# A change to a kernel

A Trainium2 kernel in raw Bass. Each change is traced through the code before it is run; then its result is given, and at the end why.

## The inputs

From the reference program:

~~~python
kernel_name = 'mk_decoder_postln_d2_seqx_r8_03e50f'
~~~

The reference program's inputs, by name, type and shape:

~~~text
x: float32 [128, 64, 128]
ctx_1024: float32 [128, 64, 128]
mask_Bx1xS2_if1: int32 [128, 1, 64]
L0_attn_Wq: float32 [128, 128]
L0_attn_Wk: float32 [128, 128]
L0_attn_Wv: float32 [256, 128]
L0_attn_Wg: float32 [256, 128]
L0_attn_Wgk1: float32 [32, 128]
L0_attn_Wgk2: float32 [128, 32]
L0_attn_bgk2: float32 [128]
L0_attn_Wout: float32 [128, 256]
L0_attn_rms_w: float32 [64]
L0_xattn_Wq: float32 [128, 128]
L0_xattn_bq: float32 [128]
L0_xattn_Wk: float32 [128, 128]
L0_xattn_bk: float32 [128]
L0_xattn_Wo: float32 [128, 128]
L0_xattn_bo: float32 [128]
L0_ffn_w_gate: float32 [512, 128]
L0_ffn_w_up: float32 [512, 128]
L0_ffn_w_down: float32 [128, 512]
L1_attn_W_attn: float32 [128, 384]
L1_attn_b_attn: float32 [384]
L1_attn_W_proj: float32 [128, 128]
L1_attn_b_proj: float32 [128]
L1_attn_temperature: float32 [1]
L1_xattn_Wq: float32 [128, 128]
L1_xattn_Wk: float32 [128, 128]
L1_xattn_Wv: float32 [128, 128]
L1_xattn_Wo: float32 [128, 128]
L1_ffn_base_w: float32 [128, 128]
L1_ffn_base_b: float32 [128]
L1_ffn_lora_A: float32 [128, 8]
L1_ffn_lora_B: float32 [8, 8, 128]
L1_ffn_router_w: float32 [8, 128]
L1_ffn_router_b: float32 [8]
~~~

## The kernel

This version passes the check below. Parts that the changes do not touch are left out, as marked.

~~~python
from contextlib import ExitStack
import numpy as np
import concourse.bass as bass
from concourse import mybir
SUBLAYERS = 6
NSEQ, SEQ, D = 128, 64, 128
P = 128
TILE = 2 * SEQ
NT = NSEQ * SEQ // TILE
G = 4
NG = NT // G
GW = G * TILE
# ... lines 13 to 16 left out
INNER = 512
E, R = 8, 8
LN_EPS = 1e-5
ROUND = float(1.5 * 2 ** 23)
HALF_OFFSET = 1536.0
ROUND_HALF = ROUND + 0x6400 + 512
# ... lines 23 to 33 left out
    return t[(t // m) % 2 == 1], t[(t // m) % 2 == 0], m
def constants():
    c = {}
    c["ident"] = np.eye(P, dtype=np.float32)
    w = np.zeros((P, LEVELS, 2, SEQ), np.float32)
    mask = np.zeros((P, LEVELS, SEQ), np.int32)
    for level in range(LEVELS):
        up, low, m = level_tokens(level)
        for i, t in enumerate(up):
            mid = t // m * m - 1
            w[mid + 1:t + 1, level, 0, i] = 1 / 32
            mask[mid + 1 - m:mid + 1, level, i] = 1
        for i, t in enumerate(low):
            mid = t // m * m + m - 1
            w[t + 1:mid + 1, level, 1, i] = 1 / 32
    c["decay_sums"] = w.reshape(P, -1)
    c["node_mask"] = mask.reshape(P, -1)
    c["gla_heads"] = (np.arange(P)[:, None] // GDK == np.arange(GH)[None, :]).astype(np.float32)
    c["octet_heads"] = ((np.arange(P)[:, None] // HD) % OH == np.arange(OH)[None, :]).astype(np.float32)
    q = np.arange(TILE) % SEQ
    left = np.zeros((P, TILE), np.float32)
    right = np.zeros((P, H, SEQ), np.float32)
    left[q, np.arange(TILE)] = 1
    k = np.arange(SEQ)
    right[:SEQ] = np.where(k[None, None, :] > k[:, None, None], NEG, 0)
    start = 2.0 ** -0.5
    slopes = np.array([start * start ** i for i in range(H)], np.float32)
    def part(a):
        return (a.view(np.uint32) & np.uint32(0xffff0000)).view(np.float32)
    rest, rest_k = slopes, slopes[:, None] * k[None, :].astype(np.float32)
    for n in range(3):
        cut, cut_k = part(rest), part(rest_k)
        rest, rest_k = rest - cut, rest_k - cut_k
        left[SEQ + n] = 1
        right[SEQ + n] = cut_k
        left[SEQ + 3 + n] = q
        right[SEQ + 3 + n] = -cut[:, None]
    c["alibi_left"] = left
    c["alibi_right"] = right.reshape(P, -1)
    return c
def back(g, p, t, k):
    groups, t = (t - k) // G, (t - k) % G
    g, p = g + groups, (p + groups) % 2
    if isinstance(g, int) and not 0 <= g < NG:
        return None
    return g, p, t
def drive(eng, early, halves, lag, peel=2):
    if not isinstance(halves, tuple):
        halves = (halves,)
    for part in range(G * len(halves)):
        early(0, 0, part)
    def group(g, p, last=False):
        for t in range(G):
            for i, half in enumerate(halves):
                half(g, p, t)
                if not last:
                    early(g + 1, 1 - p, t * len(halves) + i)
    for g in range(peel):
        group(g, g % 2)
    with eng.Fori(peel // 2, NG // 2 - 1) as j:
        group(2 * j, 0)
        group(2 * j + 1, 1)
    group(NG - 2, 0)
    group(NG - 1, 1, last=True)
    for n in range(lag):
        for half in halves:
            half(NG + n // G, n // G % 2, n % G)
# ... lines 101 to 106 stand in the diff
            self.sems[n] = self.nc.alloc_semaphore(name=f"{self.tag}_{n}")
    def clear(self):
        self.nc.clear_and_free_semaphores(list(self.sems.values()))
        self.nc.all_engine_barrier()
    def __getitem__(self, name):
        return self.sems[name]
    def await_tile(self, eng, name, g, t):
        eng.wait_ge(self.sems[name], g * G + (t + 1))
    def await_nth(self, eng, name, g, n, per):
        eng.wait_ge(self.sems[name], g * per + n)
    def free_tile(self, eng, name, g, t):
        if not (isinstance(g, int) and g < 2):
            eng.wait_ge(self.sems[name], (g - 2) * G + (t + 1))
    def free_group(self, eng, name, g, per, turn=2):
        if not (isinstance(g, int) and g < turn):
            eng.wait_ge(self.sems[name], (g - turn) * per + per)
    def free_last(self, eng, name, g, t, k):
        if isinstance(g, int) and g * G + t < k:
            return
# ... lines 126 to 131 stand in the diff
    return sh.xs[:, bass.ds(g * GW + t * TILE, n * TILE)]
def vector_norm_tile(nc, eng, sh, b, c, g, p, t, out_ps):
    c.await_tile(eng, "out_done", g, t)
    if t == 0:
        c.free_group(eng, "norm", g, 1, turn=2)
    nc.vector.tensor_tensor(b.h[:, p, t, :], out_ps[:, t * D:(t + 1) * D], tokens(sh, g, t, 1), ALU.add) \
        .then_inc(c["h"], 1)
    vector_stats(nc, eng, b, c, g, p, t)
def vector_stats(nc, eng, b, c, g, p, t):
    c.await_tile(eng, "h", g, t)
    nc.vector.bn_stats(b.stats[:, p, t, :], b.h[:, p, t, :]).then_inc(c["stats"], 1)
def vector_moments(nc, eng, b, c, g, p):
    st = b.stats[:, p, :, :]
    half = D // 2
    c.await_tile(eng, "stats", g, G - 1)
    nc.vector.tensor_tensor(b.dm[:, :], st[:, :, 1], st[:, :, 4], ALU.subtract).then_inc(c["moments"], 1)
    nc.vector.tensor_tensor(b.sm[:, :], st[:, :, 1], st[:, :, 4], ALU.add).then_inc(c["moments"], 1)
    nc.vector.tensor_tensor(b.sv[:, :], st[:, :, 2], st[:, :, 5], ALU.add).then_inc(c["moments"], 1)
    c.await_nth(eng, "moments", g, 3, 7)
    nc.vector.tensor_tensor(b.dm2[:, :], b.dm[:, :], b.dm[:, :], ALU.mult).then_inc(c["moments"], 1)
    nc.vector.tensor_scalar(b.mean[:, p, :], b.sm[:, :], 0.5, None, ALU.mult).then_inc(c["moments"], 1)
    c.await_nth(eng, "moments", g, 5, 7)
    nc.vector.scalar_tensor_tensor(b.vn[:, :], b.dm2[:, :], half / 2.0, b.sv[:, :], ALU.mult, ALU.add) \
        .then_inc(c["moments"], 1)
    c.await_nth(eng, "moments", g, 6, 7)
    nc.vector.tensor_scalar(b.ve[:, p, :], b.vn[:, :], 1.0 / D, LN_EPS, ALU.mult, ALU.add) \
        .then_inc(c["moments"], 1)
def scalar_norm_group(nc, eng, sh, b, c, g, p):
    c.await_nth(eng, "moments", g, 7, 7)
    nc.scalar.activation(b.lnv[:, p, :], b.ve[:, p, :], ACT.Ln).then_inc(c["lnv"], 1)
    c.await_nth(eng, "lnv", g, 1, 1)
    c.free_group(eng, "newton", g, 4)
    nc.scalar.activation(b.rs0[:, p, :], b.lnv[:, p, :], ACT.Exp, scale=-0.5).then_inc(c["rs0"], 1)
def vector_norm_group(nc, eng, sh, b, c, g, p):
    c.await_nth(eng, "rs0", g, 1, 1)
    y = b.rs0[:, p, :]
    nc.vector.tensor_tensor(b.n1[:, :], y, y, ALU.mult).then_inc(c["newton"], 1)
    c.await_nth(eng, "newton", g, 1, 4)
    nc.vector.tensor_tensor(b.n2[:, :], b.ve[:, p, :], b.n1[:, :], ALU.mult).then_inc(c["newton"], 1)
    c.await_nth(eng, "newton", g, 2, 4)
    nc.vector.tensor_scalar(b.n3[:, :], b.n2[:, :], -0.5, 1.5, ALU.mult, ALU.add).then_inc(c["newton"], 1)
    c.await_nth(eng, "newton", g, 3, 4)
    nc.vector.tensor_tensor(b.rstd[:, p, :], b.n3[:, :], y, ALU.mult).then_inc(c["newton"], 1)
    c.await_nth(eng, "newton", g, 4, 4)
    for t in range(G):
        last = nc.vector.tensor_scalar(tokens(sh, g, t, 1), b.h[:, p, t, :], b.mean[:, p, t:t + 1],
                                       b.rstd[:, p, t:t + 1], ALU.subtract, ALU.mult)
    last.then_inc(c["norm"], 1)
def pool_fetch(nc, eng, sh, b, c, g, p, bias=None):
    c.free_group(eng, "xT_done", g, 1)
    nc.gpsimd.tensor_copy(b.xg[:, p, :], tokens(sh, g)).then_inc(c["xg"], 1)
    if bias is not None:
        x = tokens(sh, g).rearrange("q (t d) -> q t d", d=D)
        nc.gpsimd.tensor_tensor(x, x, bias.unsqueeze(1).to_broadcast([P, G, D]), ALU.add) \
            .then_inc(c["xr"], 1)
def tensor_xT(nc, eng, sh, b, c, g, p, bank):
    c.await_nth(eng, "xg", g, 1, 1)
    for t in range(G):
        last = nc.tensor.transpose(bank[:, t * TILE:(t + 1) * TILE],
                                   b.xg[:, p, t * D:(t + 1) * D], sh.ident[:, :])
    last.then_inc(c["xT_done"], 1)
def scalar_xT(nc, eng, b, c, g, p, bank):
    c.await_nth(eng, "xT_done", g, 1, 1)
    nc.scalar.activation(b.xT[:, p, :], bank[:, :], ACT.Copy).then_inc(c["xT"], 1)
def common_buffers(sb, b):
    b.xg = sb("xg", [P, 2, GW], F32)
    b.xT = sb("xT", [P, 2, GW], F32)
# ... lines 199 to 203 left out
    b.rstd = sb("rstd", [P, 2, G], F32)
# ... lines 205 to 209 left out
COMMON_SEMS = ("xg", "xr", "xT_done", "xT", "out_done", "h", "stats", "moments", "lnv", "rs0", "newton", "norm")
def attention(nc, sh, kind, a):
# ... lines 212 to 214 left out
    with ExitStack() as ctx:
        b = Shared()
        def sb(name, shape, dt):
            return ctx.enter_context(nc.sbuf_tensor(f"{kind}_{name}", shape, dt))
# ... lines 219 to 239 left out
        cT = sb("cT", [P, 2, GW], F32)
# ... lines 241 to 255 left out
        S = [bank("S0"), bank("S1")]
# ... lines 257 to 261 left out
        c.new(*COMMON_SEMS, "weights", "prep", "zeros", "ctx0", "ctx1", "proj", "seq_op", "flat", "head_op",
# ... lines 263 to 269 left out
        if not masked:
# ... lines 271 to 273 left out
            loads += [(bv[:, :], a["bv"].rearrange("(a n) -> a n", a=1).to_broadcast([P, D])),
                      (bo[:, :], a["bo"].rearrange("(a n) -> a n", a=1).to_broadcast([P, D]))]
        if causal:
            loads += [(bias_left_f[:, :], sh.dram["alibi_left"]), (bias_right_f[:, :], sh.dram["alibi_right"]),
                      (temp[:, :], a["temperature"].rearrange("(a n) -> a n", a=1).to_broadcast([P, 1]))]
# ... lines 279 to 283 left out
        def _(sp):
            for dst, src in loads:
                sp.dma_start(dst, src).then_inc(c["weights"], 16)
            if not causal:
                def load(g, p):
                    c.free_group(sp, "v_done", g, 1)
                    sp.dma_start(cT[:, p, :], ctxT[:, bass.ds(g * GW, GW)]).then_inc(c[f"ctx{p}"], 16)
# ... lines 291 to 296 left out
        def _(pool):
# ... lines 298 to 307 left out
            def early(g, p, part):
                if part == 0:
                    pool_fetch(nc, pool, sh, b, c, g, p, None if masked else bo[:, :])
                if part == 3:
                    c.await_nth(pool, "flat", g, 1, 1)
                    c.free_group(pool, "scores", g, 2 * G)
                    for o_ in range(2):
                        nc.gpsimd.tensor_tensor(by_head[:, p, :, o_, 0, :], flat[:, p, o_, :, :],
                                                heads[:, 0:1].unsqueeze(1).to_broadcast([P, G, SEQ]),
# ... lines 317 to 322 left out
            def halve(g, p, t):
                if over_q and (n := back(g, p, t, 1)):
# ... lines 325 to 328 left out
                    nc.gpsimd.tensor_tensor(pair_sums[:, tt % 2, :].rearrange("q (h k) -> q h k", h=H),
                                            ev[:, :, 0, :], ev[:, :, 1, :], ALU.add).then_inc(c["paired"], 1)
            def rest(g, p, t):
                pass
            drive(pool, early, (halve, rest), 1, peel=4)
        @block.tensor
        def _(pe):
# ... lines 336 to 345 left out
            def early(g, p, part):
# ... lines 347 to 372 left out
            def scores(g, p, t):
                c.await_nth(pe, "head_op", g, OH + 1, OH + 1)
                c.await_nth(pe, "seq_op", g, 1, 1)
                for oc in range(2):
# ... lines 377 to 386 left out
                    if masked:
                        nc.tensor.matmul(S[oc][:, :].rearrange("q (h k) -> q h k", k=SEQ), bias_left[0:2, :],
                                         mask_b[:, bass.ds(g * G + t, 1), :].to_broadcast([2, OH, SEQ]),
# ... lines 390 to 443 left out
            drive(pe, early, (first, second), 3, peel=4)
        @block.scalar
        def _(act):
# ... lines 447 to 450 left out
            def evacuate(bank_, seq_split, p, bias, scale, name):
                for oc in range(2):
                    src = bank_[:, oc * 256:(oc + 1) * 256].rearrange("q (t k) -> q t k", k=SEQ)
                    if seq_split:
                        for s in range(2):
                            r = slice(s * SEQ, (s + 1) * SEQ)
                            last = nc.scalar.activation(by_seq[r, p, oc, :, s, :], src[r], ACT.Identity,
                                                        bias=bias[r, oc:oc + 1] if bias is not None else 0.0,
                                                        scale=scale[r, :] if scale is not None else 1.0)
                    else:
                        last = nc.scalar.activation(flat[:, p, oc, :, :], src, ACT.Identity,
                                                    bias=bias[:, oc:oc + 1] if bias is not None else 0.0,
                                                    scale=scale[:, :] if scale is not None else 1.0)
                last.then_inc(c[name], 1)
            def early(g, p, part):
# ... lines 466 to 507 left out
            drive(act, early, (first, second), 5, peel=4)
        @block.vector
        def _(dve):
# ... lines 511 to 518 left out
            elif masked:
                nc.vector.memset(qscale[:, :], float(1 / np.sqrt(8.0))).then_inc(c["rinv"], 1)
                nc.vector.tensor_copy(bias_left[0:2, :].rearrange("s (r k) -> s r k", k=SEQ),
                                      sh.ident[0:2, 0:2].unsqueeze(2).to_broadcast([2, 2, SEQ])) \
# ... lines 523 to 536 left out
            def early(g, p, part):
                if part == 4:
                    c.await_nth(dve, "v_done", g, 1, 1)
                    if over_q:
                        c.free_tile(dve, "vnorm", g, G - 1)
                        nc.vector.tensor_tensor(
                            vtok[:, p, :, :], EB[:, :].rearrange("q (t d) -> q t d", d=D),
                            bv[:, :].unsqueeze(1).to_broadcast([P, G, D]), ALU.add).then_inc(c["v"], 1)
                    else:
                        c.free_tile(dve, "pv", g, G - 1)
                        for half in range(2):
# ... lines 548 to 552 left out
                            else:
                                last = nc.vector.tensor_tensor(
                                    dst, src,
                                    bv[r, half * SEQ:(half + 1) * SEQ].rearrange("q (n c) -> q n c", c=HD)
                                    .unsqueeze(1).to_broadcast([SEQ, 2 * G, OH, HD]), ALU.add)
                        last.then_inc(c["v"], 1)
            def softmax_in(g, p, t):
                pp = t % 2
                for oc in range(2):
# ... lines 562 to 567 left out
                    nc.vector.tensor_tensor(
                        pe_in[:, pp, oc * 512:(oc + 1) * 512].rearrange("q (h k) -> q h k", k=SEQ), sv,
                        m.unsqueeze(2).to_broadcast([P, OH, SEQ]), ALU.subtract).then_inc(c["sub"], 1)
            def scale_values(g, p, t):
                pp = t % 2
                c.await_tile(dve, "paired", g, t)
                nc.vector.tensor_reduce(sums[:, pp, :], pair_sums[:, pp, :].rearrange("q (h k) -> q h k", h=H),
                                        X, ALU.add).then_inc(c["sums"], 1)
# ... lines 576 to 580 left out
                for s in range(2):
                    r = slice(s * SEQ, (s + 1) * SEQ)
                    last = nc.vector.tensor_tensor(
                        vnorm[r, pp, :, s, :].rearrange("q n (f c) -> q n f c", c=HD),
                        vtok[r, p, t, :].rearrange("q (n f c) -> q n f c", f=2, c=HD),
                        rinv[r, pp, :].rearrange("q (n f) -> q n f", f=2).unsqueeze(3)
                        .to_broadcast([SEQ, OH, 2, HD]), ALU.mult)
                last.then_inc(c["vnorm"], 1)
            def gather(g, p, t):
# ... lines 590 to 599 left out
                else:
# ... lines 601 to 606 left out
                    for s in range(2):
                        r = slice(s * SEQ, (s + 1) * SEQ)
                        last = nc.vector.tensor_tensor(
                            o[r, pp, :].rearrange("q (h c) -> q h c", c=HD), ov[r, s, :, 0:HD],
                            rinv[r, pp, :].unsqueeze(2).to_broadcast([SEQ, H, HD]), ALU.mult)
                last.then_inc(c["o"], 1)
            def first(g, p, t):
                if n := back(g, p, t, 3):
                    gather(*n)
                if n := back(g, p, t, 4):
                    gg, p2, tt = n
                    if tt == 0:
                        c.await_nth(dve, "xg" if masked else "xr", gg, 1, 1)
# ... lines 620 to 629 left out
            drive(dve, early, (first, second), 5, peel=4)
def gated_linear_attention(nc, sh, a):
    with ExitStack() as ctx:
        b = Shared()
        def sb(name, shape, dt=F32):
            return ctx.enter_context(nc.sbuf_tensor(f"gla_{name}", shape, dt))
# ... lines 636 to 638 left out
        VW = GH * GDV
# ... lines 640 to 649 left out
        held = sb("held", [P, 1])
        qT, kT, qk = (sb(n, [P, GW]) for n in ("qT", "kT", "qk"))
        qh = sb("qh", [P, GH, GW])
        h1 = sb("h1", [GDK + 1, GW])
        za, ze, zl = (sb(n, [P, GW]) for n in ("za", "ze", "zl"))
        g_ = sb("g_", [P, GW])
        vg = sb("vg", [P, 2, G, 2 * VW])
        sg, gate = sb("sg", [P, G, VW]), sb("gate", [P, 2, G, VW])
        ex = sb("ex", [P, LEVELS, 2, G * SEQ])
        up = sb("up", [P, LEVELS, GH, G * SEQ])
        low = sb("low", [P, LEVELS, GW])
# ... lines 661 to 673 left out
        c.new(*COMMON_SEMS, "weights", "zeros", "prep", "qk_done", "qkT", "qk", "h1_done", "h1", "z_done", "za",
              "ze", "zl", "g", "vg_done", "vg", "sg", "gate", "ex_done", "ex", "up", "low",
# ... lines 676 to 704 left out
        def _(pool):
# ... lines 706 to 712 left out
            def early(g, p, part):
# ... lines 714 to 728 left out
            def first(g, p, t):
                if n := back(g, p, t, 0):
# ... lines 731 to 733 left out
                    nc.gpsimd.tensor_tensor(
                        vd[:, tt % 2, :].rearrange("q (h e) -> q h e", h=GH),
                        vg[:, pp, tt, 0:VW].rearrange("q (h e) -> q h e", h=GH),
                        dg[:, pp, tt * GH:(tt + 1) * GH].unsqueeze(2).to_broadcast([P, GH, GDV]), ALU.mult) \
# ... lines 738 to 752 left out
            drive(pool, early, (first, second), 3, peel=4)
        @block.tensor
        def _(pe):
# ... lines 756 to 758 left out
            def early(g, p, part):
# ... lines 760 to 861 left out
            drive(pe, early, (first, second), 8, peel=4)
        @block.scalar
        def _(act):
            nc.scalar.preload_act_table_set("natural_log_exp_and_others")
            act.wait_ge(c["zeros"], ZEROS)
            def early(g, p, part):
# ... lines 868 to 886 left out
                if part == 3:
# ... lines 888 to 890 left out
                    nc.scalar.activation(ze[:, :], za[:, :], ACT.Exp, scale=-1.0).then_inc(c["ze"], 1)
                    c.await_nth(act, "ze", g, 1, 1)
                    c.free_group(act, "g", g, 1, turn=1)
                    nc.scalar.activation(zl[:, :], ze[:, :], ACT.Ln, bias=1.0).then_inc(c["zl"], 1)
# ... lines 895 to 914 left out
                if part == 7:
                    c.await_nth(act, "vg", g, G, G)
                    c.free_group(act, "gate", g, 1, turn=1)
                    nc.scalar.activation(sg[:, :, :], vg[:, p, :, VW:], ACT.Tanh, scale=0.5).then_inc(c["sg"], 1)
                    nc.scalar.preload_act_table_set("natural_log_exp_and_others")
            def first(g, p, t):
                if (n := back(g, p, t, 3)) and n[2] == G - 1:
# ... lines 922 to 925 left out
                    nc.scalar.activation(r0[:, :], lns[:, :], ACT.Exp, scale=-0.5).then_inc(c["r_exp"], 1)
# ... lines 927 to 933 left out
            drive(act, early, (first, lambda g, p, t: None), 9, peel=4)
        @block.vector
        def _(dve):
# ... lines 937 to 940 left out
            def early(g, p, part):
# ... lines 942 to 946 left out
                if part in (6, 7):
# ... lines 948 to 951 left out
                    for level in range(LEVELS):
                        m = SEQ >> (level + 1)
                        nc.vector.tensor_tensor(
                            up[:, level, :, es].rearrange("q h (n m) -> q h n m", m=m),
                            paired(ex[:, level, 0, es], level).unsqueeze(1).to_broadcast([P, GH, 2 * SEQ // m, m]),
                            qh[:, :, qs].rearrange("q h (n f m) -> q h n f m", f=2, m=m)[:, :, :, 1, :],
                            ALU.mult).then_inc(c["up"], 1)
                if part == 7:
                    c.await_nth(dve, "sg", g, 1, 1)
                    c.free_group(dve, "yg", g, 1)
                    nc.vector.scalar_tensor_tensor(gate[:, p, :, :], sg[:, :, :], 1.0, vg[:, p, :, VW:],
                                                   ALU.add, ALU.mult).then_inc(c["gate"], 1)
            def place(g, p, t):
                c.free_last(dve, "o_done", g, t, 2)
                for level in range(LEVELS):
# ... lines 967 to 969 left out
                    pause(dve, held)
                    nc.vector.copy_predicated(
                        at[:, t % 2, :, :].rearrange("q h (n f m) -> q h n f m", f=2, m=m)[:, :, :, 1, :],
                        paired(node[:, level, :], level).unsqueeze(1).to_broadcast([P, GH, SEQ // m, m]),
                        GP[(PAIRS * t + i) % 4][:, level % 2 * 256:(level % 2 + 1) * 256]
                        .rearrange("q (h n m) -> q h n m", h=GH, m=m)).then_inc(c["at"], 1)
            def add_diagonal(g, p, t):
                c.await_tile(dve, "o_done", g, t)
                c.await_tile(dve, "vd", g, t)
                c.free_group(dve, "y", g, 1) if t == 0 else None
                nc.vector.tensor_tensor(o[:, p, t, :], OB[:, 0:VW], vd[:, t % 2, :], ALU.add).then_inc(c["o"], 1)
            def sum_squares(g, p, t):
                c.await_tile(dve, "sq", g, t)
                nc.vector.tensor_reduce(ss[:, p, t * GH:(t + 1) * GH],
                                        sq[:, t % 2, :].rearrange("q (h e) -> q h e", h=GH), X, ALU.add) \
                    .then_inc(c["ss"], 1)
            def first(g, p, t):
                if n := back(g, p, t, 0):
                    place(*n)
            def second(g, p, t):
                if n := back(g, p, t, 1):
                    add_diagonal(*n)
                if n := back(g, p, t, 2):
                    sum_squares(*n)
                if (n := back(g, p, t, 2)) and n[2] == G - 1:
                    gg, pp, _ = n
                    c.await_tile(dve, "ss", gg, G - 1)
                    nc.vector.tensor_scalar(sse[:, :], ss[:, pp, :], 1.0 / GDV, LN_EPS, ALU.mult, ALU.add) \
                        .then_inc(c["r"], 1)
                if (n := back(g, p, t, 3)) and n[2] == G - 1:
                    gg, pp, _ = n
                    c.await_nth(dve, "r_exp", gg, 1, 1)
                    nc.vector.tensor_tensor(r1[:, :], r0[:, :], r0[:, :], ALU.mult).then_inc(c["r"], 1)
                    c.await_nth(dve, "r", gg, 2, 5)
                    nc.vector.tensor_tensor(r2[:, :], r1[:, :], sse[:, :], ALU.mult).then_inc(c["r"], 1)
                    c.await_nth(dve, "r", gg, 3, 5)
                    nc.vector.tensor_scalar(r3[:, :], r2[:, :], -0.5, 1.5, ALU.mult, ALU.add).then_inc(c["r"], 1)
                    c.await_nth(dve, "r", gg, 4, 5)
                    nc.vector.tensor_tensor(rs[:, :], r3[:, :], r0[:, :], ALU.mult).then_inc(c["r"], 1)
                    c.await_nth(dve, "r", gg, 5, 5)
                    c.free_group(dve, "yg", gg, 1, turn=1)
                    nc.vector.tensor_tensor(
                        y[:, :, :].rearrange("q t (h e) -> q (t h) e", h=GH),
                        o[:, pp, :, :].rearrange("q t (h e) -> q (t h) e", h=GH),
                        rs[:, :].unsqueeze(2).to_broadcast([P, G * GH, GDV]), ALU.mult).then_inc(c["y"], 1)
                if n := back(g, p, t, 8):
                    gg, pp, tt = n
                    if tt == 0:
                        c.await_nth(dve, "xg", gg, 1, 1)
                    vector_norm_tile(nc, dve, sh, b, c, gg, pp, tt, OUT)
                    if tt == G - 1:
                        vector_moments(nc, dve, b, c, gg, pp)
                if (n := back(g, p, t, 9)) and n[2] == G - 1:
                    vector_norm_group(nc, dve, sh, b, c, n[0], n[1])
            drive(dve, early, (first, second), 9, peel=4)
def quantised_ffn(nc, sh, a):
    with ExitStack() as ctx:
        b = Shared()
        def sb(name, shape, dt=F32):
            return ctx.enter_context(nc.sbuf_tensor(f"ffn_{name}", shape, dt))
        def bank(name, dt=F32):
            return ctx.enter_context(nc.psum_tensor(f"ffn_{name}", [P, 512 if dt == F32 else 1024], dt))
        b.h = sb("h", [P, 2, G, D])
        b.stats = sb("stats", [P, 2, G, 6])
        b.mv = sb("mv", [P, 2, G, 2])
        b.ve, b.rstd, b.shift, b.nshift = (sb(n, [P, 2, G]) for n in ("ve", "rstd", "shift", "nshift"))
        neg_half = sb("neg_half", [P, G])
        NCH = INNER // P
        w = [sb(f"w{i}", [P, INNER]) for i in range(3)]
        wr = [sb(f"wr{i}", [P, INNER]) for i in range(3)]
        wi = [sb(f"wi{i}", [P, INNER], BF16) for i in range(3)]
        wabs, wmean, wscale = sb("wabs", [P, 3]), sb("wmean", [P, 3]), sb("wscale", [P, 3])
        up_down, floor_up = sb("up_down", [P, 1]), sb("floor_up", [P, 1])
        ones = sb("ones", [P, P])
        ident = sb("ident", [P, P], F16)
# ... lines 1045 to 1051 stand in the diff
        hr = sb("hr", [P, 2, INNER])
        hqT = sb("hqT", [P, 2, INNER], BF16)
        GB, UB = [bank("G0"), bank("G1")], [bank("U0"), bank("U1")]
        XT, HT = bank("XT", F16), bank("HT", F16)
        OUT = [bank("OUT0"), bank("OUT1")]
# ... lines 1057 to 1063 stand in the diff
                 (w[2][:, :].rearrange("q (n d) -> q n d", n=NCH), a["w_down_T"].rearrange("(n q) d -> q n d", q=P))]
        NW = 16 * len(loads)
        def low_half(ap):
            return ap.bitcast(F16).rearrange("q (n two) -> q n two", two=2)[:, :, 0]
        @block.sync
        def _(sp):
            for dst, src in loads:
                sp.dma_start(dst, src).then_inc(c["weights"], 16)
            sp.wait_ge(c["weights"], NW)
        @block.gpsimd
        def _(pool):
            nc.gpsimd.memset(ones[:, :], 1.0).then_inc(c["ones"], 1)
            nc.gpsimd.memset(back_off[:, :], -HALF_OFFSET).then_inc(c["ones"], 1)
            nc.gpsimd.memset(neg_half[:, :], -0.5).then_inc(c["ones"], 1)
            pool.wait_ge(c["ones"], 3)
            pool.wait_ge(c["prep"], 1)
            def early(g, p, part):
# ... lines 1081 to 1112 stand in the diff
                nc.gpsimd.tensor_tensor(b.rstd[:, p, :], b.ve[:, p, :], neg_half[:, :], ALU.pow).then_inc(c["rstd"], 1)
                c.await_nth(pool, "rstd", g, 2, 4)
# ... lines 1115 to 1134 stand in the diff
            pe.wait_ge(c["wabs"], 3)
            nc.tensor.matmul(WS[:, 0:3], ones[:, :], wabs[:, :], start=True, stop=True).then_inc(c["wsum"], 1)
            pe.wait_ge(c["prep"], 1)
            def early(g, p, part):
                if part == 2:
                    c.await_nth(pe, "xr", g, 1, 1)
                    c.free_group(pe, "xqT", g, 1, turn=1)
                    for t in range(G):
                        last = nc.tensor.transpose(XT[:, t * P:(t + 1) * P],
                                                   low_half(xr[:, p, t * D:(t + 1) * D]), ident[:, :])
                    last.then_inc(c["xqT_done"], 1)
            def slot(g, p, t):
                if n := back(g, p, t, 0):
                    gg, pp, tt = n
                    c.await_nth(pe, "xqT", gg, 1, 1)
                    c.free_last(pe, "hh", gg, tt, 2)
                    x = xqT[:, pp, tt * TILE:(tt + 1) * TILE]
                    nc.tensor.matmul(GB[tt % 2][:, :], x, wi[0][:, :], start=True, stop=True).then_inc(c["gu"], 1)
                    nc.tensor.matmul(UB[tt % 2][:, :], x, wi[1][:, :], start=True, stop=True).then_inc(c["gu"], 1)
                if n := back(g, p, t, 2):
                    gg, _, tt = n
                    c.await_tile(pe, "hr", gg, tt)
                    c.free_last(pe, "hqT", gg, tt, 1)
                    for n_ in range(NCH):
                        last = nc.tensor.transpose(HT[:, n_ * P:(n_ + 1) * P],
                                                   low_half(hr[:, tt % 2, n_ * P:(n_ + 1) * P]), ident[:, :])
                    last.then_inc(c["hqT_done"], 1)
                    c.await_tile(pe, "hqT", gg, tt)
                    c.free_last(pe, "h", gg, tt, 2)
                    for n_ in range(NCH):
                        last = nc.tensor.matmul(OUT[tt % 2][:, tt * D:(tt + 1) * D], hqT[:, tt % 2, n_ * P:(n_ + 1) * P],
                                                wi[2][:, n_ * D:(n_ + 1) * D], start=n_ == 0, stop=n_ == NCH - 1)
                    last.then_inc(c["out_done"], 1)
            drive(pe, early, slot, 2, peel=4)
        @block.scalar
        def _(act):
            nc.scalar.preload_act_table_set("silu_and_others")
            act.wait_ge(c["ones"], 3)
            def early(g, p, part):
                if part == 2:
                    c.await_nth(act, "xqT_done", g, 1, 1)
# ... lines 1176 to 1181 stand in the diff
                    if tt == 0:
                        c.await_nth(act, "gs", gg, 1, 1)
                    c.await_nth(act, "gu", 2 * gg, 2 * tt + 1, G)
                    c.free_last(act, "hh", gg, tt, 2)
                    nc.scalar.activation(sg[:, tt % 2, :], GB[tt % 2][:, :], ACT.Silu,
                                         scale=gs[:, pp, tt:tt + 1]).then_inc(c["sg"], 1)
                if n := back(g, p, t, 2):
                    gg, _, tt = n
                    c.await_tile(act, "hqT_done", gg, tt)
# ... lines 1191 to 1197 stand in the diff
            for i in range(3):
                nc.vector.tensor_reduce(wabs[:, i:i + 1], w[i][:, :], X, ALU.add, apply_absolute_value=True) \
                    .then_inc(c["wabs"], 1)
            nc.vector.tensor_copy(ident[:, :], sh.ident[:, :]).then_inc(c["wprep"], 1)
            dve.wait_ge(c["wsum"], 1)
            nc.vector.tensor_scalar(wmean[:, :], WS[:, 0:3], 1.0 / (D * INNER), 1e-5, ALU.mult, ALU.max) \
                .then_inc(c["wprep"], 1)
            dve.wait_ge(c["wprep"], 2)
            nc.vector.reciprocal(wscale[:, :], wmean[:, :]).then_inc(c["wprep"], 1)
            nc.vector.tensor_scalar(up_down[:, :], wmean[:, 1:2], wmean[:, 2:3], None, ALU.mult) \
                .then_inc(c["wprep"], 1)
            dve.wait_ge(c["wprep"], 4)
            nc.vector.tensor_scalar(floor_up[:, :], wscale[:, 1:2], 1e-5, None, ALU.mult).then_inc(c["wprep"], 1)
            for i in range(3):
                nc.vector.tensor_scalar(wr[i][:, :], w[i][:, :], wscale[:, i:i + 1], ROUND, ALU.mult, ALU.add) \
                    .then_inc(c["wprep"], 1)
            dve.wait_ge(c["wprep"], 8)
            for i in range(3):
                nc.vector.tensor_scalar(w[i][:, :], wr[i][:, :], ROUND + 1, ROUND - 1, ALU.min, ALU.max) \
                    .then_inc(c["wprep"], 1)
            dve.wait_ge(c["wprep"], 11)
            for i in range(3):
                last = nc.vector.tensor_scalar(wi[i][:, :], w[i][:, :], ROUND, None, ALU.subtract)
            last.then_inc(c["prep"], 1)
            def early(g, p, part):
                if part != 0:
# ... lines 1224 to 1230 stand in the diff
                nc.vector.tensor_scalar(am[:, p, :], am0[:, p, :], 1e-5, 1 / 127.0, ALU.max, ALU.mult) \
                    .then_inc(c["xscale"], 1)
                c.await_nth(dve, "xscale", g, 2, 3)
                nc.vector.reciprocal(xs_[:, p, :], am[:, p, :]).then_inc(c["xscale"], 1)
            def gate_up(g, p, t):
                c.await_tile(dve, "sg", g, t)
                c.await_nth(dve, "gu", 2 * g, 2 * t + 2, G)
                c.free_last(dve, "hr", g, t, 2)
                nc.vector.tensor_tensor(hh[:, t % 2, :], UB[t % 2][:, :], sg[:, t % 2, :], ALU.mult) \
                    .then_inc(c["hh"], 1)
            def largest(g, p, t):
                c.await_tile(dve, "hh", g, t)
                nc.vector.tensor_reduce(hm[:, p, t:t + 1], hh[:, t % 2, :], X, ALU.max, apply_absolute_value=True) \
                    .then_inc(c["hm"], 1)
            def scale_inner(g, p, t):
                s = slice(t, t + 1)
                if t == 0:
                    c.await_nth(dve, "floors", g, 1, 2)
                c.await_tile(dve, "hm", g, t)
                c.free_tile(dve, "ho", g, t)
                nc.vector.tensor_scalar(h3[:, p, s], hm[:, p, s], fl[:, p, s], 1 / 127.0, ALU.max, ALU.mult) \
                    .then_inc(c["hscale"], 1)
                c.await_nth(dve, "hscale", 2 * g, 2 * t + 1, G)
                nc.vector.reciprocal(hs[:, p, s], h3[:, p, s]).then_inc(c["hscale"], 1)
            def residual(g, p, t):
# ... lines 1256 to 1262 stand in the diff
            def stats(g, p, t):
                c.await_tile(dve, "h", g, t)
                nc.vector.bn_stats(b.stats[:, p, t, :], b.h[:, p, t, :]).then_inc(c["stats"], 1)
# ... lines 1266 to 1271 stand in the diff
                cur, out = back(g, p, t, 1), back(g, p, t, 3)
                if cur:
                    gate_up(*cur)
                if out:
                    residual(*out)
                if cur:
                    largest(*cur)
                if out:
                    stats(*out)
                if cur:
                    scale_inner(*cur)
                if out and out[2] == G - 1:
                    moments(out[0], out[1])
            drive(dve, early, slot, 3, peel=4)
def lora_mixture(nc, sh, a):
    with ExitStack() as ctx:
        b = Shared()
        def sb(name, shape, dt=F32):
            return ctx.enter_context(nc.sbuf_tensor(f"mix_{name}", shape, dt))
        def bank(name):
            return ctx.enter_context(nc.psum_tensor(f"mix_{name}", [P, 512], F32))
        common_buffers(sb, b)
        base = sb("base", [P, D])
        small = sb("small", [P, E + R])
        lora = sb("lora", [E * R, D])
        base_b, router_b = sb("base_b", [P, D]), sb("router_b", [P, E])
        lg, lg2, ee = sb("lg", [P, G, E]), sb("lg2", [P, G, E]), sb("ee", [P, G, E])
        mx, esum, rm = sb("mx", [P, G]), sb("esum", [P, G]), sb("rm", [P, G])
        gt = sb("gt", [P, G, E], BF16)
        outer = sb("outer", [P, 2, G, E, R])
        outerT = sb("outerT", [E * R, 2, GW])
        EA, EB, EC = bank("EA"), bank("EB"), bank("EC")
        OUT = [bank("OUT0"), bank("OUT1")]
        c = Counts(ctx, nc, "mix")
        c.new(*COMMON_SEMS, "weights", "prep", "small", "lg", "lg2", "ee", "route", "outer", "outerT_done", "outerT")
        block = ctx.enter_context(nc.Block())
        loads = [(base[:, :], a["base_w_T"]), (small[:, 0:E], a["router_w_T"]), (small[:, E:], a["lora_A"]),
                 (lora[:, :], a["lora_B"].rearrange("e r n -> (e r) n")),
                 (base_b[:, :], a["base_b"].rearrange("(a n) -> a n", a=1).to_broadcast([P, D])),
                 (router_b[:, :], a["router_b"].rearrange("(a n) -> a n", a=1).to_broadcast([P, E]))]
        NW = 16 * len(loads)
        @block.sync
        def _(sp):
            for dst, src in loads:
                sp.dma_start(dst, src).then_inc(c["weights"], 16)
            sp.wait_ge(c["weights"], NW)
        @block.gpsimd
        def _(pool):
            pool.wait_ge(c["weights"], NW)
            def early(g, p, part):
                if part == 0:
                    pool_fetch(nc, pool, sh, b, c, g, p, base_b[:, :])
            drive(pool, early, lambda g, p, t: None, 0)
        @block.tensor
        def _(pe):
            pe.wait_ge(c["prep"], 1)
            def early(g, p, part):
                if part == 0:
                    c.free_group(pe, "xT", g, 1, turn=1)
                    tensor_xT(nc, pe, sh, b, c, g, p, EA)
                if part == 1:
                    c.await_nth(pe, "xT", g, 1, 1)
                    c.free_group(pe, "outer", g, 1, turn=1)
                    for t in range(G):
                        last = nc.tensor.matmul(EB[:, t * (E + R):(t + 1) * (E + R)],
                                                b.xT[:, p, t * TILE:(t + 1) * TILE], small[:, :],
                                                start=True, stop=True)
# ... lines 1339 to 1347 left out
            def slot(g, p, t):
# ... lines 1349 to 1356 left out
            drive(pe, early, slot, 0)
        @block.scalar
        def _(act):
            nc.scalar.preload_act_table_set("natural_log_exp_and_others")
            def early(g, p, part):
# ... lines 1362 to 1371 left out
            def slot(g, p, t):
                if (n := back(g, p, t, 1)) and n[2] == G - 1:
                    scalar_norm_group(nc, act, sh, b, c, n[0], n[1])
            drive(act, early, slot, 1)
        @block.vector
        def _(dve):
            dve.wait_ge(c["weights"], NW)
            nc.vector.tensor_scalar(lora[:, :], lora[:, :], 2.0, None, ALU.mult).then_inc(c["prep"], 1)
            def early(g, p, part):
                logits = EB[:, 0:G * (E + R)].rearrange("q (t n) -> q t n", n=E + R)
                R_ = 4
                if part == 1:
                    c.await_nth(dve, "small", g, 1, 1)
                    nc.vector.tensor_tensor(lg[:, :, :], logits[:, :, 0:E],
                                            router_b[:, :].unsqueeze(1).to_broadcast([P, G, E]), ALU.add) \
# ... lines 1387 to 1390 left out
                    nc.vector.tensor_tensor(lg2[:, :, :], lg[:, :, :], mx[:, :].unsqueeze(2).to_broadcast([P, G, E]),
                                            ALU.subtract).then_inc(c["lg2"], 1)
                if part == 2:
                    c.await_nth(dve, "ee", g, 1, 1)
                    nc.vector.tensor_reduce(esum[:, :], ee[:, :, :], X, ALU.add).then_inc(c["route"], 1)
# ... lines 1396 to 1398 left out
                    nc.vector.tensor_tensor(gt[:, :, :], ee[:, :, :], rm[:, :].unsqueeze(2).to_broadcast([P, G, E]),
# ... lines 1400 to 1402 left out
                    nc.vector.tensor_tensor(outer[:, p, :, :, :],
                                            logits[:, :, E:].unsqueeze(2).to_broadcast([P, G, E, R]),
                                            gt[:, :, :].unsqueeze(3).to_broadcast([P, G, E, R]),
                                            ALU.mult).then_inc(c["outer"], 1)
            def slot(g, p, t):
                if n := back(g, p, t, 0):
                    gg, pp, tt = n
                    if tt == 0:
                        c.await_nth(dve, "xr", gg, 1, 1)
# ... lines 1412 to 1416 left out
            drive(dve, early, slot, 1)
# ... lines 1418 to 1424 left out
    sh = Shared()
    sh.dram = d
    with ExitStack() as ctx:
        sh.xs = ctx.enter_context(nc.sbuf_tensor("xs", [P, NT * D], F32))
        sh.ident = ctx.enter_context(nc.sbuf_tensor("ident_sb", [P, P], F32))
# ... lines 1430 to 1504 left out
~~~

## The check

Each version is built for the chip and then run in the instruction-level simulator with its race detector on. The run must end, and the outputs must be finite and agree with the reference within bounds. A version can fail by a data race, a semaphore race, a deadlock, NaN or inf, wrong values, a read of memory that it has not written, or a refusal by the build. The simulator fills memory that was never written with NaN and refuses most reads of bytes that still belong to an earlier tile.

## Change 1, to the kernel above

~~~diff
--- before.py
+++ after.py
@@ -101,6 +101,7 @@
 class Counts:
     def __init__(self, ctx, nc, tag):
         self.nc, self.tag, self.sems = nc, tag, {}
+        self.new("held")
         ctx.callback(self.clear)
     def new(self, *names):
         for n in names:
@@ -126,6 +127,8 @@
         eng.wait_ge(self.sems[name], g * G + (t + 1 - k))
 def pause(eng, cell):
     eng.memset(cell[:, :], 0.0)
+def hold(eng, c):
+    eng.sem_inc(c["held"], 1)
 class Shared:
     pass
 def tokens(sh, g, t=0, n=G):
@@ -1045,7 +1048,7 @@
         back_off = sb("back_off", [P, 1])
         am0, am, xs_ = sb("am0", [P, 2, G]), sb("am", [P, 2, G]), sb("xs_", [P, 2, G])
         gs, fl, ud = (sb(n, [P, 2, G]) for n in ("gs", "fl", "ud"))
-        xr = sb("xr", [P, 2, GW])
+        xp, xr = sb("xp", [P, 2, GW]), sb("xr", [P, 2, GW])
         xqT = sb("xqT", [P, 2, GW], BF16)
         sg, hh = sb("sg", [P, 2, INNER]), sb("hh", [P, 2, INNER])
         hm, h3, hs, ho = (sb(n, [P, 2, G]) for n in ("hm", "h3", "hs", "ho"))
@@ -1057,7 +1060,7 @@
         WS = OUT[0]
         c = Counts(ctx, nc, "ffn")
         c.new("out_done", "h", "stats", "moments", "rstd", "norm", "weights", "ones", "wabs", "wsum", "wprep", "prep",
-              "xscale", "gs", "floors", "xr", "xqT_done", "xqT", "gu", "sg", "hh", "hm", "hscale", "ho", "hr",
+              "xscale", "gs", "floors", "xp", "xr", "xqT_done", "xqT", "gu", "sg", "hh", "hm", "hscale", "ho", "hr",
               "hqT_done", "hqT")
         block = ctx.enter_context(nc.Block())
         loads = [(w[0][:, :], a["w_gate_T"]), (w[1][:, :], a["w_up_T"]),
@@ -1081,32 +1084,44 @@
                 if part == 0:
                     c.await_nth(pool, "xscale", g, 2, 3)
                     c.free_tile(pool, "sg", g, G - 1)
+                    hold(pool, c)
                     nc.gpsimd.tensor_scalar(gs[:, p, :], am[:, p, :], wmean[:, 0:1], 1.0, ALU.mult, ALU.mult) \
                         .then_inc(c["gs"], 1)
                     c.await_nth(pool, "xscale", g, 3, 3)
+                    c.free_group(pool, "xr", g, 1)
+                    nc.gpsimd.tensor_tensor(xp[:, p, :].rearrange("q (t d) -> q t d", d=D),
+                                            tokens(sh, g).rearrange("q (t d) -> q t d", d=D),
+                                            xs_[:, p, :].unsqueeze(2).to_broadcast([P, G, D]), ALU.mult) \
+                        .then_inc(c["xp"], 1)
+                    c.await_nth(pool, "xp", g, 1, 1)
                     c.free_group(pool, "xqT_done", g, 1)
-                    for t in range(G):
-                        last = nc.gpsimd.tensor_scalar(xr[:, p, t * D:(t + 1) * D], tokens(sh, g, t, 1),
-                                                       xs_[:, p, t:t + 1], ROUND_HALF, ALU.mult, ALU.add)
-                    last.then_inc(c["xr"], 1)
+                    hold(pool, c)
+                    nc.gpsimd.tensor_scalar(xr[:, p, :], xp[:, p, :], 1.0, ROUND_HALF, ALU.mult, ALU.add) \
+                        .then_inc(c["xr"], 1)
                 if part == 1:
                     c.free_tile(pool, "hscale", g, G - 1)
+                    hold(pool, c)
                     nc.gpsimd.tensor_scalar(fl[:, p, :], xs_[:, p, :], floor_up[:, 0:1], 1.0, ALU.mult, ALU.mult) \
                         .then_inc(c["floors"], 1)
                     c.free_tile(pool, "ho", g, G - 1)
+                    hold(pool, c)
                     nc.gpsimd.tensor_scalar(ud[:, p, :], am[:, p, :], up_down[:, 0:1], 1.0, ALU.mult, ALU.mult) \
                         .then_inc(c["floors"], 1)
             def quantise_inner(g, p, t):
                 c.await_nth(pool, "hscale", 2 * g, 2 * t + 2, G)
                 c.free_last(pool, "hqT_done", g, t, 2)
+                hold(pool, c)
                 nc.gpsimd.tensor_scalar(hr[:, t % 2, :], hh[:, t % 2, :], hs[:, p, t:t + 1], ROUND_HALF,
                                         ALU.mult, ALU.add).then_inc(c["hr"], 1)
                 c.await_nth(pool, "floors", g, 2, 2)
                 c.free_tile(pool, "h", g, t)
+                hold(pool, c)
                 nc.gpsimd.tensor_scalar(ho[:, p, t:t + 1], h3[:, p, t:t + 1], ud[:, p, t:t + 1], 1.0,
                                         ALU.mult, ALU.mult).then_inc(c["ho"], 1)
             def norm_scales(g, p):
                 c.await_nth(pool, "moments", g, G, G)
+                c.free_group(pool, "norm", g, 1)
+                hold(pool, c)
                 nc.gpsimd.tensor_scalar(b.ve[:, p, :], b.mv[:, p, :, 1], 1.0, LN_EPS, ALU.mult, ALU.add) \
                     .then_inc(c["rstd"], 1)
                 c.await_nth(pool, "rstd", g, 1, 4)
@@ -1115,20 +1130,15 @@
                 nc.gpsimd.tensor_tensor(b.shift[:, p, :], b.mv[:, p, :, 0], b.rstd[:, p, :], ALU.mult) \
                     .then_inc(c["rstd"], 1)
                 c.await_nth(pool, "rstd", g, 3, 4)
+                hold(pool, c)
                 nc.gpsimd.tensor_scalar(b.nshift[:, p, :], b.shift[:, p, :], -1.0, 1.0, ALU.mult, ALU.mult) \
                     .then_inc(c["rstd"], 1)
-                c.await_nth(pool, "rstd", g, 4, 4)
-            def normalise(g, p, t):
-                nc.gpsimd.tensor_scalar(tokens(sh, g, t, 1), b.h[:, p, t, :], b.rstd[:, p, t:t + 1],
-                                        b.nshift[:, p, t:t + 1], ALU.mult, ALU.add).then_inc(c["norm"], 1)
             def slot(g, p, t):
                 if n := back(g, p, t, 1):
                     quantise_inner(*n)
-                if n := back(g, p, t, 7):
-                    if n[2] == 0:
-                        norm_scales(n[0], n[1])
-                    normalise(*n)
-            drive(pool, early, slot, 7, peel=4)
+                if (n := back(g, p, t, 3)) and n[2] == G - 1:
+                    norm_scales(n[0], n[1])
+            drive(pool, early, slot, 3, peel=4)
         @block.tensor
         def _(pe):
             pe.wait_ge(c["ones"], 3)
@@ -1176,6 +1186,12 @@
                     c.free_group(act, "gu", g, 2 * G)
                     nc.scalar.activation(xqT[:, p, :], XT[:, 0:GW], ACT.Identity, bias=back_off[:, 0:1]) \
                         .then_inc(c["xqT"], 1)
+            def normalise(g, p):
+                c.await_nth(act, "rstd", g, 4, 4)
+                for t in range(G):
+                    last = nc.scalar.activation(tokens(sh, g, t, 1), b.h[:, p, t, :], ACT.Identity,
+                                                bias=b.nshift[:, p, t:t + 1], scale=b.rstd[:, p, t:t + 1])
+                last.then_inc(c["norm"], 1)
             def slot(g, p, t):
                 if n := back(g, p, t, 0):
                     gg, pp, tt = n
@@ -1191,7 +1207,9 @@
                     c.free_last(act, "out_done", gg, tt, 2)
                     nc.scalar.activation(hqT[:, tt % 2, :], HT[:, 0:INNER], ACT.Identity, bias=back_off[:, 0:1]) \
                         .then_inc(c["hqT"], 1)
-            drive(act, early, slot, 2, peel=4)
+                if (n := back(g, p, t, 4)) and n[2] == G - 1:
+                    normalise(n[0], n[1])
+            drive(act, early, slot, 4, peel=4)
         @block.vector
         def _(dve):
             dve.wait_ge(c["weights"], NW)
@@ -1224,7 +1242,7 @@
                     return
                 c.free_group(dve, "gs", g, 1)
                 c.free_group(dve, "floors", g, 2)
-                c.free_group(dve, "xr", g, 1)
+                c.free_group(dve, "xp", g, 1)
                 nc.vector.tensor_reduce(am0[:, p, :], tokens(sh, g).rearrange("q (t d) -> q t d", d=D), X, ALU.max,
                                         apply_absolute_value=True).then_inc(c["xscale"], 1)
                 c.await_nth(dve, "xscale", g, 1, 3)
@@ -1256,7 +1274,7 @@
                 c.await_tile(dve, "out_done", g, t)
                 c.await_tile(dve, "ho", g, t)
                 if t == 0:
-                    c.free_group(dve, "norm", g, G)
+                    c.free_group(dve, "norm", g, 1)
                 nc.vector.scalar_tensor_tensor(b.h[:, p, t, :], OUT[t % 2][:, t * D:(t + 1) * D],
                                                ho[:, p, t:t + 1], tokens(sh, g, t, 1), ALU.mult, ALU.add) \
                     .then_inc(c["h"], 1)
@@ -1266,6 +1284,7 @@
             def moments(g, p):
                 c.await_tile(dve, "stats", g, G - 1)
                 c.free_group(dve, "rstd", g, 4)
+                hold(dve, c)
                 for t in range(G):
                     nc.vector.bn_aggr(b.mv[:, p, t, :], b.stats[:, p, t, :]).then_inc(c["moments"], 1)
             def slot(g, p, t):
~~~

### Trace

1. Hunks in order.
 - `Counts.__init__` creates a semaphore "held" in every sublayer, and `hold` does `eng.sem_inc(c["held"], 1)`.
 - FFN buffers gain `xp` [P, 2, 512] F32, and the semaphore list gains "xp".
 - Pool `early`: the four per-tile `xr` operations become one `xp` multiply and one `xr` round, and holds are added.
 - Pool `norm_scales` gains a wait on "norm" and loses its wait on rstd 4. Pool `normalise` goes, and the norm moves to lag 3.
 - Scalar gains `normalise(g, p)`, and its lag goes from 2 to 4.
 - Vector waits on "xp" in place of "xr", "norm" now counts 1 per group, and a hold precedes `bn_aggr`.

2. "held". `self.new("held")` runs after `self.nc, self.tag, self.sems` are set, so `new` finds its fields, and `clear` lists it with the others. Could increments from two engines meet a wait? Pool adds 2 + 2 + 8 + 2 = 14 per group and Vector adds 1, so the count ends at 15 × 16 = 240. No printed line waits on "held". The clear is a callback registered before the Block is entered on the same ExitStack, so it runs after the Block's exit. A possible clash with the tensor `gla_held` is no new kind of coincidence: `xr` in the FFN is already both a tensor `ffn_xr` and a semaphore `ffn_xr`. No wait can be disturbed.

3. Space. `xp` adds 2 × 512 × 4 = 4096 bytes per partition. `xs` is 64 × 128 × 4 = 32 KiB and the FFN's large buffers come to roughly 45 KiB, far below the usable 208 KiB the Trainium skill's SBUF page gives.

4. Pool part 0, group 0. Pool waits xscale >= 2, writes `gs`, waits xscale >= 3, skips both frees because g < 2, writes `xp[:, 0]`, waits xp >= 1, then writes `xr[:, 0]` and increments "xr" once. Tensor waits xr >= 1, which fits one increment per group. Group 2 waits xr >= 1 before overwriting `xp[:, 0]`, whose reader was group 0's round, and xqT_done >= 1 before overwriting `xr[:, 0]`. Group 15 waits xr >= 14, meaning group 13 is done, which has the same parity. The RAW on `xp` is covered by the await, which also covers the eight Pool cores.

5. Values of `xr`. Before: x × xs_, then + ROUND_HALF, per tile with a [P,1] scalar. After: the product is stored in fp32, then × 1.0 + ROUND_HALF. ROUND_HALF is 12582912 + 25600 + 512 = 12609024, below 2^24 and exact. `xs_[:, p, :].unsqueeze(2).to_broadcast([P, G, D])` gives each tile t its own scale. The shape [P, 4, 128] agrees across the three operands, all in SBUF, so Pool may use them. The values agree.

6. Vector's reuse of `xs_` and `am`. Does waiting on "xp" release every reader? `xs_` is read by the `xp` multiply and by `fl`. The waits `free_group(dve, "xp", g, 1)` and `free_group(dve, "floors", g, 2)` cover both. `am` is read by `gs` and `ud`, covered by "gs" and "floors", and by Vector's own `reciprocal`, covered by "xp", since Pool waits xscale >= 3 before that multiply. For g = 2 the values are xp >= 1, gs >= 1 and floors >= 2. All readers are released.

7. `fl` reuse in part 1 waits `free_tile(pool, "hscale", g, G - 1)`, which for g = 2 is hscale >= 4 although that group produces 8. Is `fl[:, 0]` overwritten early? Part 1 of group 2 comes after Pool's slot (1, t=1), where `quantise_inner` of tile (1, 0) awaited hscale >= 2·4 + 2 = 10. All of group 0's eight increments precede it on Vector, so this closes.

8. Pool `norm_scales`. With k = 3, `back(g, p, 2, 3)` gives tile 3 of group g-1, so the call falls at t = 2. It awaits moments >= 4g + 4, the four `bn_aggr` of that group. Then for g >= 2 it waits norm >= g - 1. Scalar makes one increment per group, so the value means group g-2 is normalised and `rstd[:, p]` and `nshift[:, p]` are free. rstd counts 1 (ve), 2 (pow), 3 (shift), 4 (nshift). The removed wait on 4 protected only the Pool normalise, which is gone too.

9. Scalar `normalise`. k = 4 gives tile 3 of g-1 at t = 3. It waits rstd >= 4g + 4, reachable only when all four are done, so `rstd` and `nshift` have been written under those names. The result is Identity(h · rstd + nshift), with nshift = -mean · rstd, the same expression as before. ScalarE takes [P,1] scale and bias pointers, and the Trainium skill's ScalarE page places identity-like cheap functions in every set. The last of four operations carries the increment, and that queue is strict FIFO per the TensorE page; evacuation in attention uses the same form.

10. Who else touches the tokens? `tokens(g)` is read by am0 (Vector), by `xp` (Pool) and by `residual` (Vector). Scalar's write follows rstd on Pool, which came after Pool awaited its own "xp" and "moments"; moments follows stats, which follows h. The am0 read is behind xscale, which Pool awaited. All three reads are ordered.
 `h[:, p]` is rewritten by residual tile 0 of g+2 after norm >= g + 1, so Scalar's read of group g is complete. The old value, per G, is replaced consistently in `free_group(dve, "norm", g, 1)`.

11. Deadlock. Number slots s = 4g + t.
 - Vector's residual of tile s-3 needs out_done from Tensor slot s-1 and ho from Pool slot s-2.
 - Scalar's normalise at slot 4g+3 needs Pool slot 4g+2, which needs Vector slot 4g+2, which needs Tensor slot 4g+1, which needs Scalar's hqT in slot 4g+1.
 - Each link goes to an equal or earlier slot and Scalar's is strictly earlier, so no cycle appears.
 - Vector's residual at slot 4g+3 for group g waits norm of g-2, issued by Scalar at slot 4g-1.
 - Early parts: Pool's part 0 for g+1 waits sg, xr and xqT_done of g-1, all issued long before.

12. Tails. Scalar's lag 4 runs n = 0..3. n = 3 calls slot (16, 0, 3), and k = 4 gives (15, 1, 3), the last normalise. `back` with k = 0 returns None for group 16, and with k = 2 it gives tiles 2 and 3 of group 15, then None. Pool's lag 3 ends with n = 2, giving norm_scales(15, 1). Loop trips j = 2..6 cover groups 4 to 13, and p alternates correctly. Nothing is skipped or repeated.

13. Vector's `moments`: the hold is a bare semaphore increment before `bn_aggr`. It touches no memory, and the waits on stats and rstd precede it. mv of g-2 is last read by shift, rstd count 3, behind the wait for 4.

14. Forecast: a pass. The riskiest new access is Scalar's in-place write of the tokens, closed by `c.await_nth(act, "rstd", g, 4, 4)`, with `free_group(pool, "norm", g, 1)` guarding the scales. The remaining doubt is the form of `sem_inc`, which no other printed line uses.

Verdict before the run: it passes the check (chance of passing: 86 in 100).

### Result

The version passed the check. It also gave the right result on a Trainium2 chip.

## Why change 1 passed

A near version failed with a data race:

~~~text
RaceCondition: Single-core race (core 0)
WRITE(ffn_xp) without proper synchronization with prior op READ(ffn_xp) which is Pool instruction #632, but this WRITE is only synchronized with Pool instructions through #631.
Prior Instruction I-7988 :  PL TensorScalarPtr out=[dt.float32@ffn_xr_set:[[1024, 128], [1, 512]]] in=[dt.float32@ffn_xp_set:[[512, 128], [1, 512]], 1, 12609024] op0=AluOpType.mult reverse0=False op1=AluOpType.add reverse1=False apply_transpose=False is_tensor_scalar_addr=False is_scalar_tensor_tensor=False is_tensor_tensor_scan=False negate_second_output=False  update:S[ffn_xr]++1
[cut]
~~~

From that version to this one:

~~~diff
--- before.py
+++ after.py
@@ -1049,5 +1049,5 @@
         am0, am, xs_ = sb("am0", [P, 2, G]), sb("am", [P, 2, G]), sb("xs_", [P, 2, G])
         gs, fl, ud = (sb(n, [P, 2, G]) for n in ("gs", "fl", "ud"))
-        xp, xr = sb("xp", [P, GW]), sb("xr", [P, 2, GW])
+        xp, xr = sb("xp", [P, 2, GW]), sb("xr", [P, 2, GW])
         xqT = sb("xqT", [P, 2, GW], BF16)
         sg, hh = sb("sg", [P, 2, INNER]), sb("hh", [P, 2, INNER])
@@ -1089,5 +1089,6 @@
                         .then_inc(c["gs"], 1)
                     c.await_nth(pool, "xscale", g, 3, 3)
-                    nc.gpsimd.tensor_tensor(xp[:, :].rearrange("q (t d) -> q t d", d=D),
+                    c.free_group(pool, "xr", g, 1)
+                    nc.gpsimd.tensor_tensor(xp[:, p, :].rearrange("q (t d) -> q t d", d=D),
                                             tokens(sh, g).rearrange("q (t d) -> q t d", d=D),
                                             xs_[:, p, :].unsqueeze(2).to_broadcast([P, G, D]), ALU.mult) \
@@ -1096,5 +1097,5 @@
                     c.free_group(pool, "xqT_done", g, 1)
                     hold(pool, c)
-                    nc.gpsimd.tensor_scalar(xr[:, p, :], xp[:, :], 1.0, ROUND_HALF, ALU.mult, ALU.add) \
+                    nc.gpsimd.tensor_scalar(xr[:, p, :], xp[:, p, :], 1.0, ROUND_HALF, ALU.mult, ALU.add) \
                         .then_inc(c["xr"], 1)
                 if part == 1:
~~~

The new buffer `xp` could most easily have broken: Pool writes it with `tensor_tensor` and reads it back with the rounding `tensor_scalar`, group after group. The write-to-read side is closed by `c.await_nth(pool, "xp", g, 1, 1)`. The read-to-next-write side is closed by `c.free_group(pool, "xr", g, 1)`: at group 2 it waits `xr >= 1`, at group 15 `xr >= 14`, so the round of group g-2 has completed before its half of `xp` is overwritten. Group g-1 uses the other half.

The near version had one half, `[P, GW]`, and no wait on "xr" in front of the multiply. The message names the pair's prior side outright: the write of `ffn_xp` against the read in I-7988, the round into `ffn_xr` with immediate 12609024, Pool #632, while the write was ordered only through #631. That #631 is the preceding `xp` multiply is likely; the message does not identify it.

The deciding rule is in the message: for the race detector Pool's program order is not synchronization, so the write needs a wait that shows the earlier read has completed. The GPSIMD page says that completion gates only what waits on the instruction's semaphore; the stale read it warns of is across different cores, whereas here the read and the write cover the same partitions. Every other new reuse has such a wait: Vector on "xp" for `xs_`, Pool on "norm" for the scales, Scalar on rstd before rewriting the tokens. The near version on a chip: not run.

The trace in hindsight. The forecast was right. Step 4 decided it: it found both the wait on "xp" before the round and the wait on "xr" before the next multiply, with `xr >= 1` at group 2 and `xr >= 14` at group 15. The recount gives the same: 14 + 1 holds per group over 16 groups is 240, hscale 10 in step 7, `norm >= g - 1` in step 8, and calls at (16, 0, 3) and (16, 0, 2) in step 12. The pass settles the doubt about `sem_inc` in step 14: the build accepts it. Step 14 ranked the token write as riskiest, while the near run broke at `xp`, which step 4 had closed. No finding rested on a left-out line.

To carry over. When one Pool operation is split in two through a new scratch buffer, check both directions: a wait or an explicit drain before the read of the scratch, and a wait or an explicit drain that shows the earlier read has completed before the next write of the same half.
